# A change to a kernel

A Trainium2 kernel in raw Bass. Each change is traced through the code before it is run; then its result is given, and at the end why.

## The inputs

From the reference program:

~~~python
kernel_name = 'mk_perceiver_d2_seqx_r8_9b854c'
~~~

The reference program's inputs, by name, type and shape:

~~~text
x: float32 [128, 32, 128]
ctx_1024: float32 [128, 257, 128]
mask_1x1xSxS2_fk0: float32 [1, 1, 32, 257]
mask_BxS2_bk0: bool [128, 257]
L0_attn_w_qkv: float32 [128, 3072]
L0_attn_w_out: float32 [1024, 128]
L0_attn_b_out: float32 [128]
L0_ffn_ln1_weight: float32 [128]
L0_ffn_ln1_bias: float32 [128]
L0_ffn_ln2_weight: float32 [128]
L0_ffn_ln2_bias: float32 [128]
L0_ffn_qkv_weight: float32 [192, 128]
L0_ffn_proj_weight: float32 [128, 128]
L0_ffn_router_weight: float32 [128, 8]
L0_ffn_moe_w1: float32 [8, 128, 256]
L0_ffn_moe_w2: float32 [8, 256, 128]
L1_xattn_Wq: float32 [128, 128]
L1_xattn_Wk: float32 [128, 128]
L1_xattn_Wv: float32 [128, 128]
L1_xattn_Wo: float32 [128, 128]
L1_attn_norm_w: float32 [128]
L1_attn_Wq: float32 [128, 1024]
L1_attn_Wkv: float32 [128, 1024]
L1_attn_Wout: float32 [512, 128]
L1_attn_q_gamma: float32 [16, 64]
L1_attn_k_gamma: float32 [8, 64]
L1_ffn_w1s: float32 [128, 512]
L1_ffn_w2s: float32 [128, 512]
L1_ffn_w3s: float32 [512, 128]
L1_ffn_W1: float32 [8, 128, 512]
L1_ffn_W2: float32 [8, 128, 512]
L1_ffn_W3: float32 [8, 512, 128]
L1_ffn_Wg: float32 [128, 8]
~~~

## The kernel

This version passes the check below. Parts that the changes do not touch are left out, as marked.

~~~python
from contextlib import ExitStack
import numpy as np
import concourse.bass as bass
from concourse import mybir
ALU = mybir.AluOpType
ACT = mybir.ActivationFunctionType
F32 = mybir.dt.float32
U8 = mybir.dt.uint8
U32 = mybir.dt.uint32
AX = mybir.AxisListType.X
P = 128
B, S, D = 128, 32, 128
# ... lines 13 to 31 left out
def wait(eng, sem, value):
    if isinstance(value, int) and value <= 0:
        return
    eng.wait_ge(sem, value)
def wait_apart(eng, sem, value):
    wait(eng, sem, value)
    if not isinstance(value, int):
        eng.wait_ge(sem, 1)
# ... lines 40 to 52 left out
    for _ in range(n):
# ... lines 54 to 64 left out
def deviation_phase(nc, k, name, rms=False, twice=False):
    with ExitStack() as ctx:
        sq = k.semaphore(f"{name}_sqrt_done")
        rc = k.semaphore(f"{name}_rstd_done")
        shifted = k.semaphore(f"{name}_shift_done")
# ... lines 70 to 78 left out
        def _(dve):
            dve.wait_ge(sq, 1)
            dve.reciprocal(k.RSTD[:, :], k.SD[:, :]).then_inc(rc, 1)
            if rms or twice:
# ... lines 83 to 90 left out
                dve.reciprocal(k.MS[:, :], k.SD[:, :]).then_inc(rc, 1)
# ... lines 92 to 94 left out
def stage_ctx_glu(nc, k, x, ident, ctxN, ahead):
    JZ = NJ * JC
    with ExitStack() as ctx:
        def sb(name, shape, dt=F32):
            return ctx.enter_context(nc.sbuf_tensor("glu_" + name, shape, dt))
        sems, scope = [], ExitStack()
        def sem(name):
            sems.append(scope.enter_context(nc.semaphore("glu_" + name)))
            return sems[-1]
# ... lines 104 to 135 left out
        def _(sp):
# ... lines 137 to 139 left out
            sp.dma_start(k.ident[:, :], ident).then_inc(ident_landed, 16)
# ... lines 141 to 164 left out
        def _(pe):
            def transpose(t, slot):
                pe.wait_ge(normed, t + 1)
                wait(pe, xt_ready, t)
                pe.transpose(pX[:, 0:P], xn[slot % 2][:, :], k.ident[:, :]).then_inc(turned, 1)
# ... lines 170 to 220 left out
        def _(act):
            def copy(t, slot):
                act.wait_ge(turned, t + 1)
                wait(act, h_ready, t - 1)
                act.activation(xT[slot % 2][:, :], pX[:, 0:P], ACT.Copy).then_inc(xt_ready, 1)
            def ctx_copy(t, slot, b):
                act.wait_ge(c_turned, BT * t + b + 1)
                wait(act, h_ready, t - 1)
                act.activation(cT[slot % 2][:, b, :], pC[b][:, 0:JZ], ACT.Copy).then_inc(c_even, 1)
# ... lines 230 to 233 left out
            def g_copy(t, slot):
                act.wait_ge(g_turned, t + 1)
                wait(act, y_ready, t - 1)
                act.activation(gT[slot % 2][:, :], pG[0:JC, 0:NJ * P], ACT.Copy).then_inc(gt_ready, 1)
# ... lines 238 to 317 left out
def spread(ap, n):
    return ap.unsqueeze(2).broadcast_to([ap.shape[0], ap.shape[1], n])
def stage_linear_attention(nc, k, w, wo, bo, ahead):
    H, DH = 16, 64
    HALF = 8
    W = HALF * DH
    NC = W // P
    SCALE = DH ** -0.5
    with ExitStack() as ctx:
        def sb(name, shape, dt=F32):
            return ctx.enter_context(nc.sbuf_tensor("lin_" + name, shape, dt))
        sems, scope = [], ExitStack()
        def sem(name):
            sems.append(scope.enter_context(nc.semaphore("lin_" + name)))
            return sems[-1]
# ... lines 333 to 349 left out
        OC, MC = slice(0, P), slice(P, 2 * P)
# ... lines 351 to 360 left out
        v_copied = sem("v_copied")
# ... lines 362 to 376 left out
        def _(pe):
            def x_transpose(t, slot):
                pe.wait_ge(normed, t + 1)
                wait(pe, o_copied, BT * (2 * (t - 1) - 1))
                pe.transpose(pX[:, MC], xn[slot][:, :], k.ident[:, :]).then_inc(turned, 1)
# ... lines 382 to 392 left out
            def v(t, slot, h):
                wait(pe, v_copied, unit(t, h))
# ... lines 395 to 418 left out
            def o(t, h):
                u = unit(t, h)
                pe.wait_ge(v_copied, u + 1)
# ... lines 422 to 466 left out
        def _(act):
            def x_copy(t, slot):
                act.wait_ge(turned, t + 1)
                wait(act, v_made, 2 * (t - 2) + 2)
                act.activation(xT[slot][:, :], pX[:, MC], ACT.Copy).then_inc(xt_ready, 1)
            def o_copy(t, slot, h):
                act.wait_ge(o_made, unit(t, h) + 1)
                wait(act, y_made, t - 1)
                for b in range(BT):
                    act.activation(oT[slot][:, h, :, S * b:S * b + S], pB[b][:, OC].rearrange("p (c n) -> p c n", n=S),
                                   ACT.Copy).then_inc(o_copied, 1)
            def a_copy(t, h):
                u = unit(t, h)
                wait(act, o_made, u - 1)
                for half in range(2):
                    act.wait_ge(a_made, 2 * u + 1 + half)
                    act.activation(am[h][:, half::2, :], pA[half][:, MC].rearrange("p (g n) -> p g n", n=S),
                                   ACT.Copy).then_inc(a_copied, 1)
            def qt_copy(t, h):
# ... lines 486 to 488 left out
                act.activation(qT[h][:, :, :], pQT[:, :].rearrange("p (c n) -> p c n", n=P), ACT.Copy).then_inc(qt_copied, 1)
            def body(t, slot, first, last):
                if first:
                    x_copy(t, slot)
                for h in range(2):
# ... lines 494 to 507 left out
                    act.activation(vs[h][:, :], pV[:, :], ACT.Copy, scale=SCALE).then_inc(v_copied, 1)
# ... lines 509 to 518 left out
        def _(pool):
            def k_norm(u, h):
                pool.wait_ge(krec, u + 1)
                k3 = ks[h][:, :, :].rearrange("p c (b n) -> p (c b) n", n=S)
                pool.tensor_tensor(k3, k3, spread(rk[h][:, :], S), ALU.mult).then_inc(knorm, 1)
# ... lines 524 to 538 left out
        def _(dve):
# ... lines 540 to 543 left out
            def add(t):
                dve.wait_ge(y_made, t + 1)
                dve.wait_ge(biased, t + 1)
                residual_tile(dve, k, t, pY[:, MC], added, 2 * t, 2)
# ... lines 548 to 551 left out
            def k_recip(u, h):
                dve.wait_ge(ksum, u + 1)
                dve.reciprocal(rk[h][:, :], kz[h][:, :]).then_inc(krec, 1)
            def body(t, slot, first, last):
                if first:
                    norm(t, slot)
                for h in range(2):
# ... lines 559 to 565 left out
                    if h == 0 and (not isinstance(t, int) or t >= 2):
# ... lines 567 to 572 left out
                    dve.tensor_tensor(qs[h][:, :, :], q3, spread(qm[h][:, :], DH), ALU.subtract).then_inc(qshift, 1)
# ... lines 574 to 578 left out
                    dve.tensor_tensor(ks[h][:, :, :].rearrange("p c (b n) -> p (c b) n", n=S), k3,
                                      spread(km[h][:, :], S), ALU.subtract).then_inc(kshift, 1)
# ... lines 581 to 583 left out
                    dve.reciprocal(rq[h][:, :], qz[h][:, :]).then_inc(qrec, 1)
# ... lines 585 to 591 left out
def stage_clamped_attention(nc, k, w_q, w_kv, wo, gam, nw, mask, slots, ahead):
    H, DH = 8, 64
    KH = 4
# ... lines 595 to 597 left out
    V1 = DH + 1
    with ExitStack() as ctx:
        def sb(name, shape, dt=F32):
            return ctx.enter_context(nc.sbuf_tensor("gqa_" + name, shape, dt))
        sems, scope = [], ExitStack()
        def sem(name):
            sems.append(scope.enter_context(nc.semaphore("gqa_" + name)))
            return sems[-1]
# ... lines 606 to 617 left out
        va = [sb(f"v_ones{i}", [P, KH, V1]) for i in range(4)]
# ... lines 619 to 621 left out
        rs = [sb(f"p_rsum{i}", [P, 2, 4]) for i in range(2)]
# ... lines 623 to 626 left out
        pO = k.bank[6:8]
        pS = (pT1[:, NK * P:NK * P + NQ * S], pO[0][:, 4 * V1:4 * V1 + NQ * S])
        out_both = k.psum[:, 6:8, 0:4 * V1].rearrange("p k (i d) -> p k i d", d=V1)
# ... lines 630 to 634 left out
        squared, v_copied = sem("squared"), sem("v_copied")
        ssum, smin, rnorm, scaled = sem("norm2_done"), sem("norm2_min_done"), sem("rnorm_done"), sem("qk_scaled")
        t_made, qt_copied, kt_copied = sem("qk_transposed"), sem("qT_copied"), sem("kT_copied")
        s_made, tanhed, exped, masked = sem("scores_made"), sem("tanh_done"), sem("exp_done"), sem("p_masked")
        pv_made, recip, onorm, osum = sem("pv_made"), sem("recip_done"), sem("o_normed"), sem("o_summed")
        ot_made, ot_copied, y_made = sem("o_transposed"), sem("oT_copied"), sem("y_made")
# ... lines 641 to 661 left out
        def _(pe):
            def x_transpose(t, slot):
                pe.wait_ge(normed, t + 1)
                pe.transpose(pKV[1][:, 0:P], xn[slot][:, :], k.ident[:, :]).then_inc(turned, 1)
            def q(t, slot, h):
# ... lines 667 to 669 left out
                if h:
                    wait(pe, ot_copied, t - 1)
# ... lines 672 to 678 left out
            def qk_transpose(t, h):
# ... lines 680 to 684 left out
                for c in range(NQ + NK):
                    dst = pT0 if c < NQ else pT1
                    o = (c % NQ) * P
                    m = pe.transpose(dst[:, o:o + P], qk[h][:, c * P:(c + 1) * P], k.ident[:, :])
                m.then_inc(t_made, 1)
            def scores(t, h):
# ... lines 691 to 695 left out
                for c in range(NK):
                    for part in range(2):
                        r = slice(DH * part, DH * part + DH)
                        for b in range(BT):
                            n = slice(S * b, S * b + S)
# ... lines 701 to 703 left out
            def pv(t, h, vs, tanhs):
                u = unit(t, h)
                pe.wait_ge(masked, u + 1)
                wait(pe, onorm, u)
                for part in (1, 0):
                    if part == 0:
                        pe.wait_ge(tanhed, tanhs)
                    pe.sem_inc(pe_waited, 1)
                    for i in range(4):
                        for b in range(BT):
                            n = slice(S * b, S * b + S)
                            m = pe.matmul(pO[part][n, i * V1:(i + 1) * V1], pm[h][n, 4 * part + i, :],
                                          va[vs][n, 2 * (i // 2) + part, :], start=True, stop=True)
                m.then_inc(pv_made, 1)
            def o_transpose(t, slot):
                pe.wait_ge(osum, 2 * t + 2)
                wait(pe, ot_copied, t)
                for c in range(2 * NK):
                    m = pe.transpose(pQ[1][:, c * P:(c + 1) * P], os_[slot][:, c // NK, 2 * (c % NK):2 * (c % NK) + 2, :],
                                     k.ident[:, :])
                m.then_inc(ot_made, 1)
            def y(t, slot):
                pe.wait_ge(ot_copied, t + 1)
# ... lines 727 to 731 left out
            def body(t, slot, first, last):
# ... lines 733 to 735 left out
                third = not isinstance(t, int) or t >= 2
                for h in range(2):
# ... lines 738 to 742 left out
                    if h == 0 and third:
                        o_transpose(t - 2, slot)
# ... lines 745 to 748 left out
                    if h and third:
# ... lines 750 to 752 left out
                    if not first:
                        pv(*ago(t, h, 2), v_slot(t, h, slot, 2), 2 * u - 1)
                if last:
                    u = 2 * NT
                    qk_transpose(t, 1)
                    o_transpose(t - 1, 1 - slot)
                    scores(t, 1)
                    pv(t, 0, v_slot(t, 1, slot, 1), 2 * u - 1)
                    y(t - 1, 1 - slot)
                    pv(t, 1, v_slot(t, 1, slot, 0), 2 * u)
                    o_transpose(t, slot)
# ... lines 764 to 766 left out
        def _(act):
            def x_copy(t, slot):
                act.wait_ge(turned, t + 1)
                wait(act, kv_made, 2 * (t - 2) + 2)
                act.activation(xT[slot][:, :], pKV[1][:, 0:P], ACT.Copy, scale=nw[:, 0:1]).then_inc(xt_ready, 1)
            def kt_copy(t, h):
                u = unit(t, h)
                act.wait_ge(t_made, u + 1)
                wait(act, s_made, u - 1)
                act.activation(kT[h][:, :, :], pT1[:, 0:NK * P].rearrange("p (c n) -> p c n", n=P),
                               ACT.Copy).then_inc(kt_copied, 1)
# ... lines 778 to 786 left out
            def o_copy(t, slot):
                act.wait_ge(ot_made, t + 1)
                wait(act, y_made, t - 1)
                act.activation(oT[slot][:, :], pQ[1][:, :], ACT.Copy).then_inc(ot_copied, 1)
            def body(t, slot, first, last):
                if first:
                    x_copy(t, slot)
                third = not isinstance(t, int) or t >= 2
                for h in range(2):
# ... lines 796 to 803 left out
                    wait(act, pv_made, u - 3)
                    act.activation(va[2 * slot + h][:, :, 0:DH], pKV[h][:, KH * DH:].rearrange("p (g d) -> p g d", d=DH),
                                   ACT.Copy).then_inc(v_copied, 1)
                    if h or not first:
                        kt_copy(*ago(t, h, 1))
                    if h == 0 and third:
                        o_copy(t - 2, slot)
# ... lines 811 to 814 left out
                if last:
                    kt_copy(t, 1)
                    o_copy(t - 1, 1 - slot)
                    probs(t, 1)
                    o_copy(t, slot)
            steps(act, NT, body)
        @block.gpsimd
        def _(pool):
            def o_sum(t, slot, h):
                u = unit(t, h)
                pool.wait_ge(onorm, u + 1)
                if h == 0:
                    wait(pool, ot_made, t - 1)
# ... lines 828 to 830 left out
            def p_mask(t, h):
                u = unit(t, h)
                pool.wait_ge(exped, u + 1)
                wait(pool, pv_made, u - 1)
                pool.tensor_tensor(pm[h][:, :, :], ex[h][:, :, :], mask[:, :].unsqueeze(1).broadcast_to([P, H, S]),
                                   ALU.mult).then_inc(masked, 1)
            def body(t, slot, first, last):
                if first:
                    pool.memset(zero[:, :], 0.0).then_inc(zero_set, 1)
                    for i in range(4):
                        pool.memset(va[i][:, :, DH:V1], 1.0).then_inc(const_set, 1)
                    pool.memset(half_neg[:, :], -0.5).then_inc(const_set, 1)
                    pool.wait_ge(const_set, 5)
                for h in range(2):
                    u = unit(t, h)
                    if not first and not (h == 0 and isinstance(t, int) and t < 2):
# ... lines 847 to 859 left out
        def _(dve):
# ... lines 861 to 864 left out
            def scale(t, h):
                u = unit(t, h)
                dve.wait_ge(rnorm, u + 1)
                dve.wait_ge(v_copied, u + 1)
                wait(dve, t_made, u - 1)
                dve.tensor_tensor(qk[h][:, 0:H * DH].rearrange("p (g d) -> p g d", d=DH),
                                  pQ[h][:, :].rearrange("p (g d) -> p g d", d=DH),
                                  spread(rn[h][:, 0:H], DH), ALU.mult).then_inc(scaled, 1)
                dve.tensor_tensor(qk[h][:, H * DH:].rearrange("p (g d) -> p g d", d=DH),
                                  pKV[h][:, 0:KH * DH].rearrange("p (g d) -> p g d", d=DH),
                                  spread(rn[h][:, H:H + KH], DH), ALU.mult).then_inc(scaled, 1)
            def qt_copy(t, h):
                u = unit(t, h)
                dve.wait_ge(t_made, u + 1)
                wait(dve, s_made, u - 1)
                dve.tensor_tensor(qT[h][:, :, :], pT0[:, 0:NQ * P].rearrange("p (c n) -> p c n", n=P),
                                  spread(gqk[:, h, :], P), ALU.mult).then_inc(qt_copied, 1)
            def o_norm(t, h):
                u = unit(t, h)
                dve.wait_ge(pv_made, u + 1)
                dve.reciprocal(rs[h][:, :, :], out_both[:, :, :, DH]).then_inc(recip, 1)
                dve.wait_ge(recip, u + 1)
                wait(dve, osum, u - 1)
                dve.tensor_tensor(on[h][:, :, :, :], out_both[:, :, :, 0:DH],
                                  rs[h][:, :, :].unsqueeze(3).broadcast_to([P, 2, 4, DH]), ALU.mult).then_inc(onorm, 1)
# ... lines 890 to 892 left out
            def body(t, slot, first, last):
                third = not isinstance(t, int) or t >= 2
                if first:
# ... lines 896 to 898 left out
                    for i in range(2):
                        dve.tensor_tensor(gqk[:, i, :].rearrange("p (c g) -> p c g", g=2),
                                          gsc[:, i, 0:NQ].rearrange("p (c g) -> p c g", g=2),
                                          spread(gsc[:, i, NQ:NQ + NK], 2), ALU.mult).then_inc(gamma_done, 1)
                    dve.wait_ge(gamma_done, 3)
                    norm(t, slot)
                for h in range(2):
                    u = unit(t, h)
                    if not first and not (h == 0 and isinstance(t, int) and t < 2):
                        o_norm(*ago(t, h, 3))
# ... lines 909 to 923 left out
                    if h and third:
                        add(t - 2)
                if last:
                    o_norm(t - 1, 1)
# ... lines 928 to 930 left out
                    o_norm(t, 0)
                    add(t - 1)
                    o_norm(t, 1)
                    add(t)
            steps(dve, NT, body)
def stage_norm_transpose(nc, k, name, src, rows, wb=None, wr=None, hidden=False):
    with ExitStack() as ctx:
        def sb(nm, shape, dt=F32):
            return ctx.enter_context(nc.sbuf_tensor(f"{name}_{nm}", shape, dt))
        def sem(nm):
            return k.semaphore(f"{name}_{nm}")
        pT, pL = k.bank[0:3], k.bank[3]
# ... lines 943 to 947 left out
        def _(pe):
# ... lines 949 to 951 left out
            for t in range(NT):
                pe.wait_ge(normed, t + 1)
                wait(pe, copied, t - 2)
                pe.transpose(pT[t % 3][:, 0:P], rows[:, t, :], k.ident[:, :]).then_inc(turned, 1)
# ... lines 956 to 961 left out
        def _(act):
            for t in range(NT):
                act.wait_ge(turned, t + 1)
                if wb is not None:
                    act.activation(k.LT[:, t, :], pT[t % 3][:, 0:P], ACT.Identity, bias=wb[:, 1:2],
                                   scale=wb[:, 0:1]).then_inc(copied, 1)
                else:
                    act.activation(k.LT[:, t, :], pT[t % 3][:, 0:P], ACT.Copy).then_inc(copied, 1)
        @block.vector
        def _(dve):
            for t in range(NT):
                dve.tensor_scalar(rows[:, t, :], src[:, t, :], k.MV[:, t, 0:1], rstd[:, t:t + 1],
                                  ALU.subtract, ALU.mult).then_inc(normed, 1)
            if wr is not None:
                dve.wait_ge(l_made, NT)
# ... lines 977 to 983 stand in the diff
            return ctx.enter_context(nc.sbuf_tensor("bat_" + name, shape, dt))
        sems, scope = [], ExitStack()
        def sem(name):
            sems.append(scope.enter_context(nc.semaphore("bat_" + name)))
            return sems[-1]
        hscaled = sb("head_diag_scaled", [P, QH])
# ... lines 990 to 1003 stand in the diff
        staged, f_made, kept = sem("ln_staged"), sem("qkv_made"), sem("rows_kept")
        qk_copied, v_copied, k_spread = sem("qk_copied"), sem("v_copied"), sem("k_spread")
# ... lines 1006 to 1016 stand in the diff
        @block.tensor
        def _(pe):
# ... lines 1019 to 1025 stand in the diff
            def scores(s, slot):
                pe.wait_ge(k_spread, s + 1)
                wait(pe, s_added, G * s)
                for g in range(G):
                    r = slice(32 * g, 32 * g + 32)
                    pe.matmul(pS[g][:, :], qk[slot][r, 0, :], kb[slot][r, :, :], start=True, stop=True)\
                        .then_inc(s_made, 1)
            def p_transpose(s, g):
                n = G * s + g
                pe.wait_ge(s_exp, n + 1)
                wait(pe, t_copied, n - 1)
# ... lines 1037 to 1089 stand in the diff
            def front(s, slot):
                act.wait_ge(f_made, s + 1)
                wait(act, s_made, G * (s - 1))
                wait(act, k_spread, s - 1)
# ... lines 1094 to 1145 stand in the diff
            def stage(s, slot):
                wait_apart(pool, f_made, s - 1)
                pool.tensor_copy(ls[slot][:, :], ALLT[:, :, s]).then_inc(staged, 1)
            def spread_k(s, slot):
                pool.wait_ge(qk_copied, s + 1)
                wait(pool, s_made, G * (s - 1))
                pool.tensor_tensor(kb[slot][:, :, :], qk[slot][:, 1, :].unsqueeze(1).broadcast_to([P, QH, P]),
                                   spread(hscaled[:, :], P), ALU.mult).then_inc(k_spread, 1)
            def shift(s, g):
                pool.wait_ge(s_max, G * s + g + 1)
                pool.tensor_tensor(sx[g][:, :, :], sx[g][:, :, :], spread(mx[g][:, :], P),
                                   ALU.subtract).then_inc(s_shifted, 1)
            def body(s, slot, first, last):
# ... lines 1159 to 1165 stand in the diff
                if not last:
                    stage(s + 1, 1 - slot)
                shift(s, 0)
                shift(s, 1)
                if not last:
                    spread_k(s + 1, 1 - slot)
                shift(s, 2)
                shift(s, 3)
            steps(pool, S, body)
        @block.vector
        def _(dve):
            def add(s, g):
                n = G * s + g
                dve.wait_ge(s_made, n + 1)
                wait(dve, t_made, n - 3)
                dve.tensor_tensor(sx[g][:, :, :], pS[g][:, :].rearrange("p (i n) -> p i n", n=P),
                                  cadd[:, :].unsqueeze(1).broadcast_to([P, QH, P]), ALU.add).then_inc(s_added, 1)
# ... lines 1183 to 1195 stand in the diff
                add(s, 1)
                largest(s, 1)
                add(s, 2)
                add(s, 3)
# ... lines 1200 to 1208 stand in the diff
        def sb(name, shape, dt=F32):
            return ctx.enter_context(nc.sbuf_tensor("prj_" + name, shape, dt))
        def sem(name):
            return k.semaphore("prj_" + name)
        at = [sb(f"o_T{i}", [P, P]) for i in range(2)]
        pY = k.bank[0:2]
        staged, made, chain, summed = (sem(n) for n in (
            "o_staged", "made", "chain", "x_summed"))
        block = ctx.enter_context(nc.Block())
        @block.scalar
        def _(act):
            def body(t, slot, first, last):
                wait_apart(act, made, t - 1)
                act.activation(at[slot][:, :], k.AT[:, t, :], ACT.Copy).then_inc(staged, 1)
            steps(act, NT, body)
        @block.tensor
        def _(pe):
            def body(t, slot, first, last):
                pe.wait_ge(staged, t + 1)
                wait(pe, chain, 2 * (t - 2) + 1)
                pe.matmul(pY[slot][:, 0:D], at[slot][:, :], w[:, :], start=True, stop=True).then_inc(made, 1)
# ... lines 1230 to 1246 left out
def first_of(dve, link, tmp, onehot, values, top, down):
    link(dve.tensor_tensor(tmp, values, spread(top, 8), ALU.is_equal))
    link(dve.tensor_tensor(tmp, tmp, down.unsqueeze(1).broadcast_to([P, NT, 8]), ALU.mult))
    link(dve.tensor_reduce(top, tmp, AX, ALU.max))
    link(dve.tensor_tensor(onehot, tmp, spread(top, 8), ALU.is_equal))
def stage_experts_two(nc, k, low, down, w1, w2):
# ... lines 1253 to 1257 left out
    with ExitStack() as ctx:
        def sb(name, shape, dt=F32):
            return ctx.enter_context(nc.sbuf_tensor("moe_" + name, shape, dt))
        sems, scope = [], ExitStack()
        def sem(name):
            sems.append(scope.enter_context(nc.semaphore("moe_" + name)))
            return sems[-1]
        ge = [sb(f"gelu{i}", [P, NF, TB * P]) for i in range(2)]
        ones = sb("ones", [P, P])
# ... lines 1267 to 1273 left out
        ones_set, chain, exped, sel_ready, ranked, shifted, known = (sem(n) for n in (
            "ones_set", "chain", "exp_done", "selected_ready", "ranks_made", "shifted", "shares_known"))
# ... lines 1276 to 1287 left out
        def _(pool):
            pool.memset(ones[:, :], 1.0).then_inc(ones_set, 1)
        @block.tensor
        def _(pe):
            def ranks():
                pe.wait_ge(ones_set, 1)
                pe.wait_ge(sel_ready, 1)
                pe.matmul(pR, low[:, :], sel[:, :, :], start=True, stop=True)
                pe.matmul(pC, ones[:, :], sel[:, :, :], start=True, stop=True).then_inc(ranked, 1)
# ... lines 1297 to 1302 left out
            def y(n, e):
                pe.wait_ge(gelued, NF * n + NF)
                wait(pe, added, TB * (n - WAYS + 1))
                if isinstance(n, int) and n == WAYS - 1:
# ... lines 1307 to 1336 left out
        def _(dve):
# ... lines 1338 to 1343 left out
            dve.tensor_tensor(pr[:, :, :], k.LG[:, :, :], spread(top[:, :], E), ALU.subtract).then_inc(shifted, 1)
            dve.wait_ge(exped, 1)
            link(dve.tensor_reduce(tot[:, :], pr[:, :, :], AX, ALU.add))
            link(dve.reciprocal(tot[:, :], tot[:, :]))
            link(dve.tensor_tensor(pr[:, :, :], pr[:, :, :], spread(tot[:, :], E), ALU.mult))
# ... lines 1349 to 1358 left out
            link(dve.reciprocal(tot[:, :], tot[:, :]))
            link(dve.tensor_tensor(pr[:, :, :], pr[:, :, :], spread(tot[:, :], E), ALU.mult))
# ... lines 1361 to 1394 left out
def stage_routed_experts(nc, k, low, down, at, shared, w12, w3, rows, results, out):
# ... lines 1396 to 1402 left out
    with ExitStack() as ctx:
        def sb(name, shape, dt=F32):
            return ctx.enter_context(nc.sbuf_tensor(name, shape, dt))
        sems, scope = [], ExitStack()
        def sem(name):
            sems.append(scope.enter_context(nc.semaphore("last_" + name)))
            return sems[-1]
        ones = sb("top_ones", [P, P])
# ... lines 1411 to 1424 left out
        pA, pB, pSY, pT = k.bank[0:2], k.bank[2:4], k.bank[4:6], k.bank[4:6]
        pR, pC, pY = k.bank[6], k.bank[7], k.bank[6:8]
        chain, ones_set, sel_ready, ranked, slots_known = (sem(n) for n in (
            "chain", "ones_set", "selected_ready", "ranks_made", "slots_known"))
# ... lines 1429 to 1456 left out
        def _(pool):
            pool.memset(ones[:, :], 1.0).then_inc(ones_set, 1)
# ... lines 1459 to 1474 left out
        def _(pe):
# ... lines 1476 to 1490 left out
            def ranks():
                pe.wait_ge(ones_set, 1)
                pe.wait_ge(sel_ready, 1)
                pe.matmul(pR[:, 0:NT * E], low[:, :], sel[:, :, :], start=True, stop=True)
                pe.matmul(pC[:, 0:NT * E], ones[:, :], sel[:, :, :], start=True, stop=True).then_inc(ranked, 1)
            def transpose(t, slot):
                pe.wait_ge(landed[slot], 16 * (t // WAYS + 1) if isinstance(t, int) else
                           16 * ((t - slot) // WAYS + 1))
                wait(pe, xt_ready, t - 1)
                pe.transpose(pT[slot % 2][:, 0:P], xr[slot][:, :], k.ident[:, :]).then_inc(turned, 1)
# ... lines 1501 to 1549 left out
        def _(act):
# ... lines 1551 to 1554 left out
            def x_copy(t, slot):
                act.wait_ge(turned, t + 1)
                wait(act, h_made, 2 * (t - 1))
                act.activation(xT[slot % 2][:, :], pT[slot % 2][:, 0:P], ACT.Copy).then_inc(xt_ready, 1)
            def y_copy(t, slot):
                act.wait_ge(y_made, t + 1)
                half = t // 2 if isinstance(t, int) else (t - slot % 2) // 2
                wait(act, stored[slot % 2], 16 * half)
                act.activation(yo[slot % 2][:, :], pY[slot % 2][:, 0:D], ACT.Copy).then_inc(y_copied, 1)
# ... lines 1564 to 1581 left out
        def _(dve):
# ... lines 1583 to 1631 left out
            link(dve.tensor_tensor(full[:, :, :], spread(need[:, :], NT),
                                   at[:, 0:NT].unsqueeze(1).broadcast_to([P, E, NT]), ALU.is_gt))
# ... lines 1634 to 1649 left out
            link(dve.tensor_tensor(past[:, :, :], ends[n][:, :].unsqueeze(1).broadcast_to([P, ST, E]),
                                   spread(at[:, :], E), ALU.is_le))
# ... lines 1652 to 1670 left out
def stage_cross_attention(nc, k, d, preloaded, ahead):
    G, QH, HD = 4, 4, 8
    NC, LAST = 2, J - 1
    PADDED = 1e9
    with ExitStack() as ctx:
        def sb(name, shape, dt=F32):
            return ctx.enter_context(nc.sbuf_tensor("xat_" + name, shape, dt))
        sems, scope = [], ExitStack()
        def sem(name):
            sems.append(scope.enter_context(nc.semaphore("xat_" + name)))
            return sems[-1]
# ... lines 1682 to 1697 left out
        va = [sb(f"v{i}", [P, NC + 1, P]) for i in range(2)]
# ... lines 1699 to 1702 left out
        rs = [sb(f"p_rsum{i}", [P, G]) for i in range(2)]
        pt = [[sb(f"p_T{i}_{g}", [P, NC * P]) for g in range(G)] for i in range(2)]
# ... lines 1705 to 1708 left out
        RC, OC = slice(0, P), slice(P, 2 * P)
        VC, PC, LC = slice(0, NC * P), slice(NC * P, (NC + 1) * P), slice((NC + 1) * P, (NC + 1) * P + BT)
# ... lines 1711 to 1718 left out
        v_made, v_copied = sem("v_made"), sem("v_copied")
        s_made, s_masked, s_exp = sem("scores_made"), sem("scores_masked"), sem("exp_done")
        t_made, pa_copied, pd_copied = sem("p_transposed"), sem("pT_copied_by_act"), sem("pT_copied_by_dve")
        recip, no_made, n_copied, o_kept = sem("recip_done"), sem("o_made"), sem("rsum_copied"), sem("o_kept")
# ... lines 1723 to 1749 left out
        def _(pe):
# ... lines 1751 to 1767 left out
            def o(t, slot, j, at):
                u = BT * t + j
                pe.wait_ge(recip, u + 1)
                pe.wait_ge(v_copied, u + 1)
# ... lines 1772 to 1794 left out
            def x_transpose(t, slot, at):
                pe.wait_ge(normed, t + 1)
                pe.transpose(unit_bank(*at)[:, 0:P], xn[slot][:, :], k.ident[:, :]).then_inc(turned, 1)
# ... lines 1798 to 1808 left out
            def p_transpose(t, slot, j, g, at):
                n = G * (BT * t + j) + g
                pe.wait_ge(s_exp, n + 1)
                dst = unit_bank(*at)
                for c in range(NC):
                    m = pe.transpose(dst[:, c * P:(c + 1) * P], sx[j % 2][g][:, c * P:(c + 1) * P], k.ident[:, :])
                m.then_inc(t_made, 1)
            def body(t, slot, first, last):
                if first:
                    pe.wait_ge(wo_ready, QH)
# ... lines 1819 to 1822 left out
                for j in range(BT):
# ... lines 1824 to 1829 left out
                    if some:
# ... lines 1831 to 1837 left out
                        else:
                            wait(pe, v_copied, u - 1)
# ... lines 1840 to 1842 left out
                    if some:
                        if j == 0:
                            wait(pe, added, 2 * (t - 2) + 1)
                        elif j == 1:
                            wait(pe, v_copied, u - 1)
# ... lines 1848 to 1869 left out
                if last:
# ... lines 1871 to 1873 left out
                    pe.wait_ge(v_copied, u - 1)
# ... lines 1875 to 1888 left out
        def _(act):
            def x_copy(t, slot, at):
                act.wait_ge(turned, t + 1)
                wait(act, q_made, t - 1)
                act.activation(xT[slot][:, :], unit_bank(*at)[:, 0:P], ACT.Copy).then_inc(xt_ready, 1)
            def v_copy(t, slot, j, at):
# ... lines 1895 to 1898 left out
                if j == 0:
                    act.activation(vl[slot][:, :], unit_bank(*at)[:, LC], ACT.Copy).then_inc(vl_copied, 1)
                act.activation(va[j % 2][:, :, :], unit_bank(*at)[:, 0:PC.stop].rearrange("p (c f) -> p c f", f=P),
                               ACT.Copy).then_inc(v_copied, 1)
            def exp(t, slot, j, g):
                u = BT * t + j
                act.wait_ge(s_masked, G * u + g + 1)
                if g == 0:
                    wait(act, recip, u - 1)
                act.activation(sx[j % 2][g][:, 0:J], sx[j % 2][g][:, 0:J], ACT.Exp, bias=mn[j % 2][g][:, 0:1], scale=-1.0,
                               accum_out=sm[j % 2][:, g:g + 1]).then_inc(s_exp, 1)
            def n_copy(t, slot, j, at):
# ... lines 1911 to 1913 left out
                act.activation(nb[j % 2][:, :, :], unit_bank(*at)[:, RC].rearrange("p (h q) -> p h q", q=S),
                               ACT.Copy).then_inc(n_copied, 1)
            def t_copy(t, slot, j, g, at):
                u = BT * t + j
                act.wait_ge(t_made, G * u + g + 1)
                wait(act, no_made, u - 1)
                act.activation(pt[j % 2][g][:, :], unit_bank(*at)[:, 0:NC * P], ACT.Copy).then_inc(pa_copied, 1)
# ... lines 1921 to 2016 left out
        def _(dve):
# ... lines 2018 to 2042 left out
            def t_copy(t, slot, j, g, at):
                u = BT * t + j
                dve.wait_ge(t_made, G * u + g + 1)
                wait(dve, no_made, u - 1)
                dve.tensor_copy(pt[j % 2][g][:, :], unit_bank(*at)[:, 0:NC * P]).then_inc(pd_copied, 1)
            def reciprocal(t, slot, j):
                u = BT * t + j
                dve.wait_ge(s_exp, G * u + G)
                wait(dve, no_made, u - 1)
                dve.reciprocal(rs[j % 2][:, :], sm[j % 2][:, :]).then_inc(recip, 1)
# ... lines 2053 to 2117 left out
        def sb(name, shape, dt=F32):
            return ctx.enter_context(nc.sbuf_tensor(name, shape, dt))
        k.psum = ctx.enter_context(nc.psum_tensor("bank", [P, 8, 512], F32))
        k.bank = [k.psum[:, i, :] for i in range(8)]
# ... lines 2122 to 2129 left out
        k.ident = sb("ident", [P, P])
# ... lines 2131 to 2269 left out
~~~

## The check

Each version is built for the chip and then run in the instruction-level simulator with its race detector on. The run must end, and the outputs must be finite and agree with the reference within bounds. A version can fail by a data race, a semaphore race, a deadlock, NaN or inf, wrong values, a read of memory that it has not written, or a refusal by the build. The simulator fills memory that was never written with NaN and refuses most reads of bytes that still belong to an earlier tile.

## Change 1, to the kernel above

~~~diff
--- before.py
+++ after.py
@@ -977,7 +977,8 @@
                 dve.tensor_copy(k.LG[:, :, :], pL[:, 0:8 * NT].rearrange("p (t e) -> p t e", e=8)).then_inc(l_copied, 1)
 def stage_batch_attention(nc, k, w_q, w_k, w_v, hdiag, cadd):
     G, QH, HD = 4, 4, 8
-    V1 = HD + 1
+    W, AT0 = 32, 24
+    VB = 2 * AT0 + HD
     SCALE = HD ** -0.5
     with ExitStack() as ctx:
         def sb(name, shape, dt=F32):
@@ -990,14 +991,16 @@
         ls = [sb(f"ln_s{i}", [P, P]) for i in range(2)]
         qk = [sb(f"qk_T{i}", [P, 2, P]) for i in range(2)]
         kb = [sb(f"k_blocks{i}", [P, QH, P]) for i in range(2)]
-        va = [sb(f"v_ones{i}", [P, G, V1]) for i in range(2)]
+        va = [sb(f"v_between_zeros{i}", [P, G, VB]) for i in range(2)]
+        ones = sb("ones_between_zeros", [P, VB])
         sx = [sb(f"scores{g}", [P, QH, P]) for g in range(G)]
         mx = [sb(f"max{g}", [P, QH]) for g in range(G)]
-        pt = [sb(f"p_T{g}", [P, QH * P]) for g in range(G)]
-        rs = sb("rsum", [P, G * QH])
-        ao = sb("o", [P, G * QH, HD])
+        pt = [[sb(f"p_T{i}_{g}", [P, QH * P]) for g in range(G)] for i in range(2)]
+        rs = [sb(f"rsum{i}", [P, P]) for i in range(2)]
         pS, pT, pO, pF = k.bank[0:4], k.bank[4:6], k.bank[6], k.bank[7]
-        QKC, VC, MC = slice(0, 2 * P), slice(2 * P, 2 * P + G * HD), slice(3 * P, 4 * P)
+        QKC, VC = slice(0, 2 * P), slice(2 * P, 2 * P + G * HD)
+        OC = [slice(2 * P * i, 2 * P * i + P) for i in range(2)]
+        RC = [slice(2 * P * i + P, 2 * P * i + 2 * P) for i in range(2)]
         ALLT = k.LT[:, :, :].rearrange("p t (b s) -> p (t b) s", s=S)
         ALLA = k.AT[:, :, :].rearrange("p t (b s) -> p (t b) s", s=S)
         ones_set, scaled = sem("ones_set"), sem("head_diag_scaled")
@@ -1006,11 +1009,9 @@
         s_made, s_added, s_max, s_shifted, s_exp = (sem(n) for n in (
             "scores_made", "scores_masked", "max_done", "scores_shifted", "exp_done"))
         t_made, t_copied, pv_made = sem("p_transposed"), sem("pT_copied"), sem("pv_made")
-        recip, o_normed, ot_made, ot_copied = sem("recip_done"), sem("o_normed"), sem("o_transposed"), sem("oT_copied")
+        recip, o_normed = sem("recip_done"), sem("o_normed")
         ctx.callback(leave_stale, k, sems, scope)
         block = ctx.enter_context(nc.Block())
-        def third(s):
-            return not isinstance(s, int) or s >= 2
         @block.sync
         def _(sp):
             clear_stale(sp, k)
@@ -1019,7 +1020,6 @@
             def front(s, slot):
                 pe.wait_ge(staged, s + 1)
                 wait(pe, v_copied, s)
-                wait(pe, ot_copied, s - 2)
                 pe.matmul(pF[:, 0:P], w_q[:, :], ls[slot][:, :], start=True, stop=True)
                 pe.matmul(pF[:, P:2 * P], w_k[:, :], ls[slot][:, :], start=True, stop=True)
                 pe.matmul(pF[:, VC], ls[slot][:, :], w_v[:, :], start=True, stop=True).then_inc(f_made, 1)
@@ -1037,53 +1037,38 @@
                 for i in range(QH):
                     m = pe.transpose(pT[g % 2][:, i * P:(i + 1) * P], sx[g][:, i, :], k.ident[:, :])
                 m.then_inc(t_made, 1)
-            def pv(s, slot, g):
-                pe.wait_ge(t_copied, G * s + g + 1)
+            def pv(s, slot):
+                pe.wait_ge(t_copied, G * s + G)
                 pe.wait_ge(v_copied, s + 1)
-                if g == 0:
-                    wait(pe, o_normed, s)
-                for i in range(QH):
-                    o = (g * QH + i) * V1
-                    m = pe.matmul(pO[:, o:o + V1], pt[g][:, i * P:(i + 1) * P], va[slot][:, g, :],
-                                  start=True, stop=True)
+                wait(pe, o_normed, s - 1)
+                for out, of in ((OC[slot], lambda g, at: va[slot][:, g, at]), (RC[slot], lambda g, at: ones[:, at])):
+                    for i in range(QH):
+                        at = slice(AT0 - HD * i, AT0 - HD * i + W)
+                        for g in range(G):
+                            m = pe.matmul(pO[W * g:W * g + W, out], of(g, at), pt[slot][g][:, i * P:(i + 1) * P],
+                                          start=(i == 0), stop=(i == QH - 1))
                 m.then_inc(pv_made, 1)
-            def o_transpose(s, fronts):
-                pe.wait_ge(o_normed, s + 1)
-                wait(pe, ot_copied, s)
-                pe.wait_ge(v_copied, fronts)
-                pe.transpose(pF[:, MC], ao[:, :, :], k.ident[:, :]).then_inc(ot_made, 1)
             def body(s, slot, first, last):
                 if first:
                     warm_up(pe, k, pO, 4)
-                    pe.wait_ge(ones_set, 2)
+                    pe.wait_ge(ones_set, 4)
                     front(s, slot)
                 scores(s, slot)
                 if first:
                     warm_up(pe, k, pO, 6)
                 else:
-                    pv(s - 1, 1 - slot, 0)
-                    if third(s):
-                        o_transpose(s - 2, s + 1)
                     p_transpose(s - 1, 2)
-                    pv(s - 1, 1 - slot, 1)
+                    p_transpose(s - 1, 3)
                 if not last:
                     front(s + 1, 1 - slot)
-                if not first:
-                    p_transpose(s - 1, 3)
-                    pv(s - 1, 1 - slot, 2)
                 p_transpose(s, 0)
                 if not first:
-                    pv(s - 1, 1 - slot, 3)
+                    pv(s - 1, 1 - slot)
                 p_transpose(s, 1)
                 if last:
-                    pv(s, slot, 0)
-                    o_transpose(s - 1, s + 1)
                     p_transpose(s, 2)
-                    pv(s, slot, 1)
                     p_transpose(s, 3)
-                    pv(s, slot, 2)
-                    pv(s, slot, 3)
-                    o_transpose(s, s + 1)
+                    pv(s, slot)
             steps(pe, S, body)
         @block.scalar
         def _(act):
@@ -1094,52 +1079,44 @@
                 act.activation(qk[slot][:, :, :], pF[:, QKC].rearrange("p (w n) -> p w n", n=P),
                                ACT.Copy).then_inc(qk_copied, 1)
             def v_copy(s, slot):
-                wait(act, pv_made, G * (s - 1))
-                act.activation(va[slot][:, :, 0:HD], pF[:, VC].rearrange("p (g d) -> p g d", d=HD),
+                wait(act, pv_made, s - 1)
+                act.activation(va[slot][:, :, AT0:AT0 + HD], pF[:, VC].rearrange("p (g d) -> p g d", d=HD),
                                ACT.Copy).then_inc(v_copied, 1)
             def exp(s, g):
                 act.wait_ge(s_shifted, G * s + g + 1)
                 act.activation(sx[g][:, :, :], sx[g][:, :, :], ACT.Exp).then_inc(s_exp, 1)
-            def t_copy(s, g):
-                n = G * s + g
-                act.wait_ge(t_made, n + 1)
-                wait(act, pv_made, n - 3)
-                act.activation(pt[g][:, :], pT[g % 2][:, :], ACT.Copy).then_inc(t_copied, 1)
-            def o_copy(s):
-                wait_apart(act, ot_made, s + 1)
-                act.activation(ALLA[:, :, s], pF[:, MC], ACT.Copy).then_inc(ot_copied, 1)
+            def t_copy(s, slot, g):
+                act.wait_ge(t_made, G * s + g + 1)
+                wait(act, pv_made, s - 1)
+                act.activation(pt[slot][g][:, :], pT[g % 2][:, :], ACT.Copy).then_inc(t_copied, 1)
             def keep_row(t):
                 act.activation(k.HID[:, t, :], k.X[:, t, :], ACT.Identity, bias=k.SHIFT[:, ts(t, 1)],
                                scale=k.RSTD[:, ts(t, 1)]).then_inc(kept, 1)
             def body(s, slot, first, last):
                 if first:
-                    act.wait_ge(ones_set, 2)
+                    act.wait_ge(ones_set, 4)
                     front(s, slot)
                     v_copy(s, slot)
                 else:
-                    t_copy(s - 1, 1)
+                    t_copy(s - 1, 1 - slot, 1)
                     v_copy(s, slot)
                     exp(s - 1, 2)
                     exp(s - 1, 3)
-                    if third(s):
-                        o_copy(s - 2)
-                    t_copy(s - 1, 2)
+                    t_copy(s - 1, 1 - slot, 2)
                 exp(s, 0)
                 if not last:
                     front(s + 1, 1 - slot)
                 if not first:
-                    t_copy(s - 1, 3)
+                    t_copy(s - 1, 1 - slot, 3)
                 exp(s, 1)
-                t_copy(s, 0)
+                t_copy(s, slot, 0)
                 keep_row(s)
                 if last:
-                    t_copy(s, 1)
+                    t_copy(s, slot, 1)
                     exp(s, 2)
                     exp(s, 3)
-                    o_copy(s - 1)
-                    t_copy(s, 2)
-                    t_copy(s, 3)
-                    o_copy(s)
+                    t_copy(s, slot, 2)
+                    t_copy(s, slot, 3)
             steps(act, S, body)
         @block.gpsimd
         def _(pool):
@@ -1159,7 +1136,10 @@
                 if first:
                     stage(s, slot)
                     for i in range(2):
-                        pool.memset(va[i][:, :, HD:V1], 1.0).then_inc(ones_set, 1)
+                        pool.memset(va[i][:, :, :], 0.0).then_inc(ones_set, 1)
+                    pool.memset(ones[:, :], 0.0).then_inc(ones_set, 1)
+                    pool.wait_ge(ones_set, 3)
+                    pool.memset(ones[:, AT0:AT0 + HD], 1.0).then_inc(ones_set, 1)
                     pool.tensor_scalar(hscaled[:, :], hdiag[:, :], SCALE, 0.0, ALU.mult, ALU.add).then_inc(scaled, 1)
                     pool.wait_ge(scaled, 1)
                     spread_k(s, slot)
@@ -1183,13 +1163,11 @@
             def largest(s, g):
                 dve.wait_ge(s_added, G * s + g + 1)
                 dve.tensor_reduce(mx[g][:, :], sx[g][:, :, :], AX, ALU.max).then_inc(s_max, 1)
-            def o_norm(s):
-                dve.wait_ge(pv_made, G * s + G)
-                o3 = pO[:, 0:G * QH * V1].rearrange("p (g d) -> p g d", d=V1)
-                dve.reciprocal(rs[:, :], o3[:, :, HD]).then_inc(recip, 1)
+            def o_norm(s, slot):
+                dve.wait_ge(pv_made, s + 1)
+                dve.reciprocal(rs[slot][:, :], pO[:, RC[slot]]).then_inc(recip, 1)
                 dve.wait_ge(recip, s + 1)
-                wait(dve, ot_made, s)
-                dve.tensor_tensor(ao[:, :, :], o3[:, :, 0:HD], spread(rs[:, :], HD), ALU.mult).then_inc(o_normed, 1)
+                dve.tensor_tensor(ALLA[:, :, s], pO[:, OC[slot]], rs[slot][:, :], ALU.mult).then_inc(o_normed, 1)
             def body(s, slot, first, last):
                 add(s, 0)
                 largest(s, 0)
@@ -1200,9 +1178,9 @@
                 largest(s, 2)
                 largest(s, 3)
                 if not first:
-                    o_norm(s - 1)
+                    o_norm(s - 1, 1 - slot)
                 if last:
-                    o_norm(s)
+                    o_norm(s, slot)
             steps(dve, S, body)
 def stage_projection(nc, k, w):
     with ExitStack() as ctx:
~~~

### Trace

1. Hunks in order.
   - Constants: `V1` goes; `W, AT0 = 32, 24` and `VB` = 56 arrive.
   - Buffers: `va` becomes [P, 4, 56], `ones` [P, 56] is new, `pt` and `rs` get two slots, and `ao` and `MC` go. `OC` is 0:128 or 256:384 and `RC` is 128:256 or 384:512, all inside bank 6.
   - Semaphores: `ot_made`, `ot_copied` and `third` go.
   - PE: `front` loses a wait. `pv` becomes one call per step, and the output transpose goes.
   - ACT: `v_copy` and `t_copy` take new waits, and `o_copy` goes.
   - Pool: three zero memsets, a wait, and a memset of ones.
   - DVE: `o_norm` takes a slot and writes `ALLA[:, :, s]` directly.

2. Do the windows place V correctly? `at = slice(AT0 - HD * i, AT0 - HD * i + W)` gives 24:56, 16:48, 8:40 and 0:32. V sits at 24:32, so inside the window it falls at 0:8, 8:16, 16:24 and 24:32. Output row 32g + 8i + d matches the order of the old transposed `ao`. The largest index is 56 = `VB`. Each matmul is [128,32] by [128,128], with output at partition 0, 32, 64 or 96, which is a legal column tile. Layout and bounds hold.

3. Do the accumulation groups destroy each other? `start=(i == 0)` clears bits over bank 6 in quadrant g only. For `OC`, i runs 0 to 3 with the four g's in four separate quadrants. Only after all sixteen matmuls does `RC` start, and its start clears the bits again. The Trainium skill's PSUM page says clearing touches bits, not data, so the finished `OC` and the other slot's columns keep their values. Four shifted windows fill all 32 rows of a quadrant, so no denominator row is left at zero. The row sum is repeated over eight d rows, as the division needs. The values are right.

4. Who writes the zeros and ones before they are read? Pool clears `va[0]`, `va[1]` and `ones` (three increments), passes `pool.wait_ge(ones_set, 3)`, and then sets `ones[:, 24:32]` (fourth). PE and ACT both do `wait_ge(ones_set, 4)` before `front`. ACT's V write goes inside an already cleared region. Nothing is read unwritten.

5. Is slot reuse covered? `t_copy(s)` writes `pt[slot]` after `wait(act, pv_made, s - 1)`. At s=2 that is 1, so pv(0), the last reader of slot 0, is finished. At s=31 it is 30, so pv(29) is finished. `v_copy` has the same bound for `va[slot]`. `pv` waits `t_copied` ≥ 4s+4 and `v_copied` ≥ s+1. For `sx`, `add` waits `t_made` ≥ 4s+g-3, which is the transpose of (s-1, g). These close.

6. Does the new order deadlock? In body 1, PE runs scores(1), p_transpose(0,2), p_transpose(0,3), front(2), p_transpose(1,0), pv(0), p_transpose(1,1). p_transpose(0,3) needs `t_copied` 2, which is t_copy(0,1), ACT's first item in body 1, plus exp(0,3), which ACT issues before its front(2). p_transpose(1,0) needs `t_copied` 3, and t_copy(0,2) precedes exp(1,0). pv(0) needs t_copy(0,3), which ACT reaches after front(2). DVE's o_norm(0) comes after all four maxima of step 1, and pv(0) needs only the first of them. The cycle never forms, and body 31 continues in the same direction.

7. Are the removed waits still needed? `wait(pe, ot_copied, s - 2)` in `front` and `pe.wait_ge(v_copied, fronts)` in `o_transpose` kept `MC` traffic apart from the other columns of bank 7. Their bytes were disjoint, so they were bank guards. With `MC` gone no such pair remains in bank 7.

8. Is bank 6 guarded in the same way? pv(s) has `wait(pe, o_normed, s - 1)`, which proves o_norm(s-2) only. o_norm(s-1) reads the other slot's `OC` and `RC`: disjoint columns, but the same bank and all four quadrants. The PSUM page says a TensorE write and a VectorE read of one bank and quadrant collide even on disjoint columns. So another order must separate pv(s) from o_norm(s-1).

9. Middle trip, s=10. pv(10) is issued in body 11 after p_transpose(11,0), which waits `s_exp` ≥ 45. That needs exp(11,0), shift(11,0) and largest(11,0). DVE issued o_norm(9) at the end of body 10, before add(11,0). VectorE is strict FIFO, and its page says a next op does not start until the pipe empties. PE's MATMULs also go in order. So o_norm(9) precedes pv(10) through that chain. The first trip, pv(1) against o_norm(0), closes through largest(2,0) likewise.

10. Last trip. In body 31 PE issues pv(30), p_transpose(31,1), (31,2), (31,3) and pv(31). DVE issues add and largest for g=0..3, then o_norm(30), then o_norm(31). pv(31) waits `t_copied` ≥ 128, `v_copied` ≥ 32 and `o_normed` ≥ 30. The 30 is met by o_norm(29). `t_copied` 128 leads back to exp(31,3), shift(31,3) and largest(31,3), which DVE issues before o_norm(30). Does anything lead from o_norm(30) to PE? Its increments go to `recip`, read by DVE alone, and to `o_normed`, whose 31st increment pv(31) does not require. So pv(31) writes columns 256:512 of bank 6 while o_norm(30) may still be reading columns 0:256. pv(30) finishing only permits o_norm(30) to begin; it does not finish it. This pair is unordered. Three transposes and copies stand between, so a typical timing would separate them, but no semaphore does.

11. Remaining operands. The DVE multiply has one PSUM input and one SBUF input, and the strided SBUF output `ALLA[:, :, s]` is legal. `dve.wait_ge(recip, s + 1)` stands right before that register-indexed write, whereas the removed `o_copy` used `wait_apart`. The reason for that helper is not printed, so this is a lesser doubt. The space total cannot be formed; growth is roughly 9 to 10 KiB, mostly `pt`.

12. Weighing: arithmetic, initialisation, slots and progress hold. The fault met is the bank 6 pair of step 10, absent in the loop and present in the tail, where the loop's implicit order ends. Whether it is reported depends on the detector judging banks by order rather than by times; the old bank guards of step 7 suggest order. The forecast is a PSUM bank conflict reported as a data race, with a pass as the main alternative.

Verdict before the run: it fails with a data race (chance of passing: 36 in 100).

### Result

The version failed with a data race.

~~~text
PsumBankConflict: PSUM bank conflict (core 0): PE WRITE(bank) and the earlier DVE READ(bank) both use PSUM bank 6, partitions 0-31, and nothing orders them: the earlier instruction is DVE instruction #1287 and engine PE is only synchronized with DVE instructions through #1285.
Prior Instruction I-4896 : DVE TensorTensor wait:S[bat_recip_done]>=31 out=[dt.float32@attn_T_set+30:[[4096, 128], [32, 128]]] in=[dt.float32@bank_set+3072:[[4096, 128], [1, 128]], dt.float32@bat_rsum0_set:[[128, 128], [1, 128]]] op=AluOpType.mult  update:S[bat_o_normed]++1
Current Instruction I-4326 :  PE Matmult wait:S[bat_o_normed]>=30 out=[dt.float32@bank_set+3328:[[4096, 32], [1, 128]]] in=[dt.float32@bat_p_T1_0_set:[[512, 128], [1, 128]], dt.float32@bat_v_between_zeros1_set+24:[[224, 128], [1, 32]]] start_tensor_calc=True stop_tensor_calc=False tile_size=(128, 32) tile_position=(0, 0) 
~~~

## Trying a fix

Step 10 found it: the PE Matmult with `bat_o_normed` >= 30 is `pv(31)`, and DVE #1287, waiting `bat_recip_done` >= 31, is the multiply of `o_norm(30)` on bank 6. `pv(s)` must wait for `o_norm(s-1)`, so its count must be `s`.

~~~diff
--- before.py
+++ after.py
@@ -1041,5 +1041,5 @@
                 pe.wait_ge(t_copied, G * s + G)
                 pe.wait_ge(v_copied, s + 1)
-                wait(pe, o_normed, s - 1)
+                wait(pe, o_normed, s)
                 for out, of in ((OC[slot], lambda g, at: va[slot][:, g, at]), (RC[slot], lambda g, at: ones[:, at])):
                     for i in range(QH):
~~~

`pv(31)` now needs 31 increments, so both reads of `o_norm(30)` are finished. No cycle arises: `o_norm(30)` needs only `pv(30)`, issued earlier, and in the loop `p_transpose(s + 1, 0)` already implies `o_norm(s-1)`. The uncounted increment of `o_norm(s)` follows `pv(s)`, hence the wait. The run built and reached the tail, which eases the doubt about space and the register-indexed write. A hidden fault in a later stage or in the values remains the risk. Chance of passing: 92 in 100.

The patched version passed the check.

The pass confirms that the full wait orders `pv(31)` after `o_norm(30)` and exposes no further fault; the patched version was not run on a chip. The patch cures the fault. It gives up only the tail overlap of that pair and keeps both column slots. "needs only `pv(30)`" is too narrow: `o_norm(30)` also waits for its own `recip` and, in queue order, for `add(31, 3)` with `t_made` ≥ 124, all supplied before `pv(31)`.

## Why change 1 failed

The deciding rule is in the Trainium skill's PSUM page: two engines on one bank and quadrant collide even at disjoint columns. Separate `OC` and `RC` slots therefore keep the bytes apart, but not the bank.

Before the change, `wait(pe, o_normed, s)` under `if g == 0:` made each step's first PE write to bank 6 wait for the previous step's `o_norm`.

A run on a chip would go wrong if the two overlapped: the page measured error 1004 and wrong reads. Whether the two overlap on a chip was not measured.

The trace in hindsight. Step 10 decided it, and its pair and its wait are the ones reported.

Step 1 lists `third` under the semaphores, but it is a Python helper function; nothing rests on that.

Step 11's "roughly 9 to 10 KiB" can be made exact. The printed shapes give +8192 for `pt`, +1504 for `va`, +224 for `ones`, +960 for `rs` and -512 for `ao`: 10,368 bytes, just over 10 KiB.

Step 9 leaned on the DVE pipe emptying, which the VectorE page qualifies for ops that are not held; its ordering conclusion agrees with PE being synchronized through #1285.

Step 12's doubt is settled: the checker judges by order. Step 11's doubt about `recip` also stands in the patched version, so this check does not object to it.

To carry over. When a change splits a PSUM bank into column slots and loosens the writer's wait by one step, look for an order between that writer and the other slot's reader, and trace the last iteration separately, because an order lent by the next iteration's work is missing there.
